# A change to a kernel

A Trainium2 kernel in raw Bass. Each change is traced through the code before it is run; then its result is given, and at the end why.

## The inputs

From the reference program:

~~~python
kernel_name = 'mk_seq_postln_d1_jaxref_r8_00c926'
~~~

The reference program's inputs, by name, type and shape:

~~~text
L0_attn_src: float32 [4, 1024, 128]
L0_attn_ln1_g: float32 [128]
L0_attn_ln1_b: float32 [128]
L0_attn_ln2_g: float32 [128]
L0_attn_ln2_b: float32 [128]
L0_attn_W1: float32 [128, 512]
L0_attn_b1: float32 [512]
L0_attn_W2: float32 [512, 128]
L0_attn_b2: float32 [128]
L0_ffn_w_q: float32 [128, 2048]
L0_ffn_bn_gamma: float32 [2048]
L0_ffn_bn_beta: float32 [2048]
L0_ffn_keys: float32 [8, 32, 2, 128]
L0_ffn_down_embed: float32 [1024, 128]
L0_ffn_up_embed: float32 [1024, 128]
~~~

## The kernel

This version passes the check below. Parts that the changes do not touch are left out, as marked.

~~~python
from contextlib import ExitStack
import concourse.bass as bass
from concourse import mybir
ALU = mybir.AluOpType
ACT = mybir.ActivationFunctionType
AX_X = mybir.AxisListType.X
F32 = mybir.dt.float32
BF16 = mybir.dt.bfloat16
F16 = mybir.dt.float16
P = 128
HEADS = 16
DH = 8
W = 32
WIN = 3 * W
GROUPS = 4
BLOCKS = P // W
VW = 33
FF = 512
FC = FF // P
PK_HEADS = 8
KEYS = 32
TOPK = 8
EXPERTS = KEYS * KEYS
EC = EXPERTS // P
PH = 2 * PK_HEADS
EPS = 1e-5
MASKED = -1e30
FAR = -200.0
SLACK = 2.0 ** -21
RING = 4
TABLES = "natural_log_exp_and_others"
def attention_and_product_keys(nc, x, x_wrapped, ln1_g, ln1_b, ln2_g, ln2_b, w1, b1, w2, b2, w_q, w_qT,
                               gamma, beta, keysT, downT, up, out):
    tokens = x.shape[0]
    NT = tokens // P
    NQ = NT // 4
    TB = 8
    PAIRS = NT // 2
    with ExitStack() as ctx:
        def sb(name, shape, dt=F32):
            return ctx.enter_context(nc.sbuf_tensor(name, shape, dt))
        def sem(name):
            return ctx.enter_context(nc.semaphore(name))
        def two(name, shape, dt=F32):
            return [sb(f"{name}{p}", shape, dt) for p in range(2)]
        def two_sems(name):
            return [sem(f"{name}{p}") for p in range(2)]
        ps = ctx.enter_context(nc.psum_tensor("ps", [P, 8, 512], F32))
# ... lines 49 to 74 left out
        beta_sb = sb("beta_sb", [P, PH])
        downT_sb = sb("downT_sb", [P, EXPERTS])
        up_sb = sb("up_sb", [P, EC, P])
        xT = sb("xT", [P, W + tokens + W])
        kept = sb("kept", [P, tokens])
        x4 = two("x4", [P, 4, P])
# ... lines 81 to 86 left out
        SCORES = GROUPS * BLOCKS * WIN
# ... lines 88 to 118 left out
        c_sim = sb("c_sim", [P, PH * KEYS])
        xT_tile = two("xT_tile", [P, P])
        sim = two("sim", [P, PH, KEYS])
        top = two("top", [P, PH, TOPK])
# ... lines 123 to 197 left out
        xT_staged = sem("xT_staged")
        down_done = sem("down_done")
        gelu_done = sem("gelu_done")
        sim_done = sem("sim_done")
        sim_copied = sem("sim_copied")
        top_done = sem("top_done")
        top_step = sem("top_step")
# ... lines 205 to 214 left out
        partsT_done = sem("partsT_done")
        partsT_copied = sem("partsT_copied")
        grid_done = sem("grid_done")
        gridexp_done = sem("gridexp_done")
# ... lines 219 to 228 left out
        N_WEIGHTS = 15
        block = ctx.enter_context(nc.Block())
        def need(eng, s, n):
            if not isinstance(n, int) or n > 0:
                eng.wait_ge(s, n)
        def hold(eng):
            eng.sem_inc(seq, 1)
        def over_pairs(eng, n, body):
            body(0, True, False)
            with eng.Fori(1, n - 1) as i:
                body(i, False, False)
            body(n - 1, False, True)
        def bcast(ap, dim, n):
            wide = ap.unsqueeze(dim)
            return wide.broadcast_to([n if d == dim else size for d, size in enumerate(wide.shape)])
        def stretch(ap, n):
            return ap.broadcast_to(list(ap.shape[:-1]) + [n])
        def tok(t, n=P):
            return bass.ds(t * P, n)
        @block.sync
        def _(sp):
# ... lines 250 to 252 left out
            for dst, src in (
# ... lines 254 to 256 left out
                (wq_sb[:], w_q), (wqT_sb[:], w_qT), (keysT_sb[:], keysT), (gamma_sb[:], gamma), (beta_sb[:], beta),
                (downT_sb[:], downT), (up_sb[:], up.rearrange("(c p) d -> p c d", p=P)),
            ):
                sp.dma_start(dst, src).then_inc(weights_in, 16)
# ... lines 261 to 265 left out
            def b1_loads(i, first, last):
                for p in range(2):
                    t = 2 * i + p
                    need(sp, v_ready, t - 1)
                    for b in range(BLOCKS):
                        sp.dma_start(v_raw[p][:, b, :], x_wrapped[bass.ds(t * P + b * W, WIN), :]).then_inc(v_in[p], 16)
                    need(sp, r1_done, t - 1)
                    sp.dma_start(x_tile[p][:], x[tok(t), :]).then_inc(x_in[p], 16)
            over_pairs(sp, PAIRS, b1_loads)
            def b2_loads(i, first, last):
                for q in range(2):
                    n = 2 * i + q
                    if first:
                        sp.wait_ge(a_transposed, NQ)
                    need(sp, xlnb_ready, n - 1)
                    sp.dma_start(x4[q][:], x[bass.ds(n * 512, 512), :].rearrange("(a p) d -> p a d", p=P)
                                 ).then_inc(x4_in[q], 16)
            over_pairs(sp, NQ // 2, b2_loads)
            def stores(i, first, last):
                for p in range(2):
                    t = 2 * i + p
                    sp.wait_ge(out_ready, t + 1)
                    sp.dma_start(out[tok(t), :], out_tile[p][:]).then_inc(stored[p], 16)
            over_pairs(sp, PAIRS, stores)
            for p in range(2):
                sp.wait_ge(stored[p], 16 * PAIRS + 16)
        @block.gpsimd
        def _(pool):
            nc.gpsimd.memset(minus_half[:], -0.5)
            nc.gpsimd.memset(ones[:], 1.0)
            nc.gpsimd.memset(zeros[:], 0.0)
            nc.gpsimd.memset(xT[:, 0:W], 0.0)
            nc.gpsimd.memset(xT[:, W + tokens:W + tokens + W], 0.0)
            for q in range(2):
                nc.gpsimd.memset(v_ones[q][:], 1.0)
# ... lines 301 to 313 left out
            def b1_operands(i, first, last):
                for p in range(2):
                    t = 2 * i + p
                    need(pool, scores_done, GROUPS * (t - 1))
                    hold(pool)
                    nc.gpsimd.tensor_copy(window[p][:], xT[:, tok(t, P + 2 * W)]).then_inc(operands_ready, 1)
                    pool.wait_ge(operands_ready, 5 * t + 1)
                    hold(pool)
# ... lines 322 to 325 left out
                    need(pool, v_in[p], 16 * BLOCKS * (i + 1))
                    need(pool, pv_done, GROUPS * (t - 1))
                    hold(pool)
                    nc.gpsimd.tensor_copy(v_ones[p][:, :, :, 0:32].rearrange("p b g d -> p (b g) d"),
                                          v_raw[p][:].rearrange("p b (g d) -> p (b g) d", g=GROUPS)).then_inc(v_ready, 1)
            over_pairs(pool, PAIRS, b1_operands)
            pool.wait_ge(weights_in, 16 * N_WEIGHTS)
            def rsqrt(k):
                pool.wait_ge(var_done, k)
                hold(pool)
                nc.gpsimd.tensor_tensor(rstd[:], var_eps[:], minus_half[:, 0:4], ALU.pow).then_inc(rstd_done, 1)
            def stage_in(n, q, first_pair):
                pool.wait_ge(r1_done, 4 * n + 4)
                need(pool, x1_done, n - 1)
                hold(pool)
                nc.gpsimd.tensor_copy(r1[q][:].rearrange("p a d -> p (a d)"), kept[:, bass.ds(n * 512, 512)]
                                      ).then_inc(r1_staged, 1)
            def side_sums(n, i, q):
                pool.wait_ge(x4_in[q], 16 * (NQ // 2) + 16 * (i + 1))
                need(pool, x3_done, n - 1)
                hold(pool)
                nc.gpsimd.tensor_tensor(x_lnb[q][:], x4[q][:], bcast(ln2_b_all[:], 1, 4), ALU.add
                                        ).then_inc(xlnb_ready, 1)
                pool.wait_ge(x1_done, n + 1)
                need(pool, r2_done, n - 1)
                hold(pool)
                nc.gpsimd.tensor_tensor(x1_b2[q][:], x1[q][:], bcast(b2_all[:], 1, 4), ALU.add
                                        ).then_inc(x1b2_done, 1)
            stage_in(0, 0, True)
            rsqrt(1)
            def b2_pool(i, first, last):
                for q in range(2):
                    n = 2 * i + q
                    if not (last and q == 1):
                        stage_in(n + 1, 1 - q, first)
                        rsqrt(3 * n + 2)
                    side_sums(n, i, q)
                    end = 1 if last and q == 1 else 0
                    rsqrt(3 * n + 3 - end)
                    rsqrt(3 * n + 4 - end)
                    pool.wait_ge(x3_done, n + 1)
                    hold(pool)
                    nc.gpsimd.tensor_copy(kept[:, bass.ds(n * 512, 512)].rearrange("p (a d) -> p a d", a=4),
                                          x3[q][:, :, 0:P]).then_inc(x3_kept, 1)
            over_pairs(pool, NQ // 2, b2_pool)
            pool.wait_ge(c_dve, 5)
            hold(pool)
            nc.gpsimd.tensor_tensor(q_rstd[:], q_var[:], minus_half[:, 0:PH], ALU.pow).then_inc(c_pool, 1)
            pool.wait_ge(x3T_copied, NQ)
            def stage_x(t, p):
                need(pool, down_done, 2 * (t - 1))
                hold(pool)
                nc.gpsimd.tensor_copy(xT_tile[p][:], xT[:, tok(t)]).then_inc(xT_staged, 1)
            def split(t, p):
                pool.wait_ge(top_done, t + 1)
                hold(pool)
                nc.gpsimd.tensor_tensor(sim_rel[:], sim[p][:], stretch(top[p][:, :, 0:1], KEYS), ALU.subtract
                                        ).then_inc(part_step, 1)
                pool.wait_ge(part_step, 3 * t + 1)
                hold(pool)
                nc.gpsimd.tensor_scalar(sim_rel[:], sim_rel[:], FAR, None, ALU.max).then_inc(part_step, 1)
                pool.wait_ge(part_step, 3 * t + 2)
                need(pool, partsT_done, t)
                hold(pool)
                view = parts[:].rearrange("p h (a b) k -> p a b h k", a=2)
                rel = sim_rel[:].rearrange("p (a h) k -> p a h k", a=2)
                nc.gpsimd.tensor_copy(view[:, :, 0], rel).then_inc(part_step, 1)
                pool.wait_ge(part_step, 3 * t + 3)
                hold(pool)
                nc.gpsimd.tensor_tensor(view[:, :, 1], rel, view[:, :, 0], ALU.subtract).then_inc(parts_done, 1)
            def normaliser(t, p):
                pool.wait_ge(bestexp_done, t + 1)
                hold(pool)
                e = best_exp[p]
                nc.gpsimd.tensor_tensor(half_sums[:], e[:, :, 0:4], e[:, :, 4:8], ALU.add).then_inc(z_step, 1)
                pool.wait_ge(z_step, 2 * t + 1)
                hold(pool)
                nc.gpsimd.tensor_tensor(quarter_sums[:], half_sums[:, :, 0:2], half_sums[:, :, 2:4], ALU.add
                                        ).then_inc(z_step, 1)
                pool.wait_ge(z_step, 2 * t + 2)
                hold(pool)
                nc.gpsimd.tensor_tensor(z[:], quarter_sums[:, :, 0], quarter_sums[:, :, 1], ALU.add).then_inc(z_done, 1)
                pool.wait_ge(lnz_done, t + 1)
                need(pool, gridexp_done, PK_HEADS * (t - 1))
                hold(pool)
                nc.gpsimd.tensor_scalar(minus_lnz[p][:], ln_z[:], -1.0, None, ALU.mult).then_inc(minus_lnz_done, 1)
                nc.gpsimd.tensor_scalar(last_arg[:], best[p][:, :, TOPK - 1], 1.0 + SLACK, -SLACK, ALU.mult, ALU.add
                                        ).then_inc(minus_lnz_done, 1)
                pool.wait_ge(minus_lnz_done, 2 * t + 2)
                hold(pool)
                nc.gpsimd.tensor_tensor(last_arg[:], last_arg[:], minus_lnz[p][:], ALU.add).then_inc(args_done, 1)
            stage_x(0, 0)
            stage_x(1, 1)
            split(0, 0)
            normaliser(0, 0)
            split(1, 1)
            def d_pool(i, first, last):
                for p in range(2):
                    t = 2 * i + p
                    if not (first and p == 0):
                        pool.wait_ge(d_var, t)
                        hold(pool)
                        nc.gpsimd.tensor_tensor(rstd4[:], var4[:], minus_half[:, 0:1], ALU.pow).then_inc(d_rstd, 1)
                    if not last:
                        stage_x(t + 2, p)
                    if not (last and p == 1):
                        normaliser(t + 1, 1 - p)
                    if not last:
                        split(t + 2, p)
            over_pairs(pool, PAIRS, d_pool)
            pool.wait_ge(d_var, NT)
            hold(pool)
            nc.gpsimd.tensor_tensor(rstd4[:], var4[:], minus_half[:, 0:1], ALU.pow).then_inc(d_rstd, 1)
        @block.tensor
        def _(pe):
            pe.wait_ge(ident_ready, 2)
            def a_transpose(i, first, last):
                for q in range(2):
                    n = 2 * i + q
                    pe.wait_ge(x4_in[q], 16 * (i + 1))
                    need(pe, a_copied, n - 1)
                    for a in range(4):
                        mm = nc.tensor.transpose(ps[:, q, a * P:(a + 1) * P], x4[q][:, a, :], ident[:])
                    mm.then_inc(a_transposed, 1)
            over_pairs(pe, NQ // 2, a_transpose)
            pe.wait_ge(consts_ready, 6)
            pe.wait_ge(band_ready, 2)
            nc.tensor.matmul(ps[:, 2, 0:WIN], spread4[:], band[:], start=True, stop=True).then_inc(band_spread, 1)
            pe.wait_ge(mask_ready, 3)
            def scores(t, p, mask_at):
                pe.wait_ge(operands_ready, 5 * (t + 1))
                for g in range(GROUPS):
                    if g % 2 == 0:
                        need(pe, shift_done, 2 * (t - 1) + g // 2 + 1)
                        if isinstance(t, int) and t == 0:
                            pe.wait_ge(a_copied, NQ)
                    nc.tensor.matmul(ps[:, g, 0:BLOCKS * WIN], ident_bf[:], mask[:, mask_at], start=True, stop=False,
                                     skip_group_check=True)
                for b in range(BLOCKS):
                    for g in range(GROUPS):
                        rows = slice(32 * g, 32 * g + 32)
                        mm = nc.tensor.matmul(ps[:, g, b * WIN:(b + 1) * WIN], queries[p][rows, b],
                                              window[p][rows, b * W:b * W + WIN], start=False, stop=True,
                                              skip_group_check=True)
                        if b == BLOCKS - 1:
                            mm.then_inc(scores_done, 1)
            def probs_transpose(t, p):
                for g in range(GROUPS):
                    pe.wait_ge(exp_done, 2 * t + g // 2 + 1)
                    need(pe, pt_copied, GROUPS * t + g - 1)
                    if g == 0:
                        need(pe, r1_done, t - 1)
                    for b in range(BLOCKS):
                        mm = nc.tensor.transpose(ps[0:WIN, 4 + g % 2, b * P:(b + 1) * P],
                                                 probs[p][:, g * BLOCKS + b, :], ident[:])
                    mm.then_inc(pt_done, 1)
            def values(t, p):
                pe.wait_ge(v_ready, t + 1)
                for g in range(GROUPS):
                    pe.wait_ge(pt_copied, GROUPS * t + g + 1)
                    if g % 2 == 0:
                        need(pe, norm_done, 2 * (t - 1) + g // 2 + 1)
                    for b in range(BLOCKS):
                        k = (g % 2) * BLOCKS + b
                        mm = nc.tensor.matmul(ps[:, 6 + g // 2, k * VW:(k + 1) * VW], probsT[g][:, b, :],
                                              v_ones[p][:, b, g, :], start=True, stop=True)
                    mm.then_inc(pv_done, 1)
            def attn_out(t, p, copied):
                pe.wait_ge(norm_done, 2 * t + 2)
                pe.wait_ge(pt_copied, copied)
                view = heads_out[p][:].rearrange("p (g b) c -> p b g c", g=GROUPS)
                for b in range(BLOCKS):
                    mm = nc.tensor.matmul(ps[32 * b:32 * b + 32, 4, 0:P], fold4[:], view[:, b], start=True, stop=True)
                mm.then_inc(attn_done, 1)
            def mask_of(r):
                return bass.ds(r * BLOCKS * WIN, BLOCKS * WIN)
            def b1_tile(t, p, r_next, first, last):
                probs_transpose(t, p)
                if not (first and p == 0):
                    attn_out(t - 1, 1 - p, GROUPS * t + 3)
                if not (last and p == 1):
                    scores(t + 1, 1 - p, mask_of(r_next))
                values(t, p)
            scores(0, 0, mask_of(0))
            BP = TB // 2
            for p in range(2):
                b1_tile(p, p, p + 1, True, False)
            with pe.Fori(1, BP) as j:
                b1_tile(2 * j, 0, 2 * j + 1, False, False)
                b1_tile(2 * j + 1, 1, (2 * j + 2) % TB, False, False)
            with pe.Fori(1, NT // TB - 1) as s:
                with pe.Fori(0, BP) as j:
                    b1_tile(s * TB + 2 * j, 0, 2 * j + 1, False, False)
                    b1_tile(s * TB + 2 * j + 1, 1, (2 * j + 2) % TB, False, False)
            with pe.Fori(0, BP - 1) as j:
                b1_tile(NT - TB + 2 * j, 0, 2 * j + 1, False, False)
                b1_tile(NT - TB + 2 * j + 1, 1, 2 * j + 2, False, False)
            for p in range(2):
                b1_tile(NT - 2 + p, p, TB - 1, False, True)
            attn_out(NT - 1, 1, GROUPS * NT)
            pe.wait_ge(weights_in, 16 * N_WEIGHTS)
            pe.wait_ge(shift_done, 2 * NT)
            pe.wait_ge(r1_done, NT)
            pe.wait_ge(norm_done, 2 * NT)
            nc.tensor.matmul(ps[:, 5, 0:P + 1], ident_bf[:], zeros[:], start=True, stop=False,
                             skip_group_check=True)
            def feed_forward(n, q):
                pe.wait_ge(x1_done, n + 1)
                need(pe, x1T_copied, n)
                for a in range(4):
                    mm = nc.tensor.transpose(ps[:, 0, a * P:(a + 1) * P], x1[q][:, a, :], ident[:])
                mm.then_inc(x1T_done, 1)
                pe.wait_ge(x1T_copied, n + 1)
                for c in range(FC):
                    need(pe, relu_done, FC * n + c - 1)
                    nc.tensor.matmul(ps[:, 1 + c % 2, :], w1_sb[:, c * P:(c + 1) * P], x1T[:], start=True, stop=True
                                     ).then_inc(ff1_done, 1)
                pe.wait_ge(relu_done, FC * (n + 1))
                need(pe, r2_done, n)
                for a in range(4):
                    for c in range(FC):
                        mm = nc.tensor.matmul(ps[:, 3, a * P:(a + 1) * P], hidT[:, c, a * P:(a + 1) * P],
                                              w2_sb[:, c, :], start=(c == 0), stop=(c == FC - 1))
                mm.then_inc(ff2_done, 1)
            def result_products(n, q):
                pe.wait_ge(x3_done, n + 1)
                need(pe, x3T_copied, n)
                for a in range(4):
                    mm = nc.tensor.transpose(ps[:, 4, a * P:(a + 1) * P], x3[q][:, a, 0:P], ident[:])
                mm.then_inc(x3T_done, 1)
                for a in range(4):
                    mm = nc.tensor.matmul(ps[:, 5, 0:P + 1], x3[q][:, a, 0:P], x3[q][:, a, :], start=False, stop=True,
                                          skip_group_check=True)
                mm.then_inc(gram_done, 1)
            feed_forward(0, 0)
            def b2_pe(i, first, last):
                for q in range(2):
                    if not (last and q == 1):
                        feed_forward(2 * i + q + 1, 1 - q)
                    result_products(2 * i + q, q)
            over_pairs(pe, NQ // 2, b2_pe)
            pe.wait_ge(c_dve, 1)
            nc.tensor.matmul(ps[0:1, 6, 0:P], cov[:, P:P + 1], ident[:], start=True, stop=True).then_inc(c_pe, 1)
            pe.wait_ge(c_dve, 2)
            nc.tensor.matmul(ps[:, 7, 0:P], mean_row[:], mean_row[:], start=True, stop=True).then_inc(c_pe, 1)
            pe.wait_ge(c_dve, 3)
            pe.wait_ge(x3T_copied, NQ)
            for k in range(PH):
                mm = nc.tensor.matmul(ps[:, k // 3, (k % 3) * (P + 1):(k % 3 + 1) * (P + 1)],
                                      wq_sb[:, k * P:(k + 1) * P], cov[:], start=True, stop=True)
            mm.then_inc(c_pe, 1)
            pe.wait_ge(c_dve, 8)
            for k in range(PH):
                nc.tensor.matmul(ps[:, 6, k * KEYS:(k + 1) * KEYS], wqT_sb[:, k, :], keys_scaled[:, k, :],
                                 start=True, stop=True)
            nc.tensor.matmul(ps[:, 7, :], ones[:], keys_shifted[:].rearrange("p a k -> p (a k)"), start=True, stop=True
                             ).then_inc(c_pe, 1)
            pe.wait_ge(c_dve, 10)
            def down(t, p):
                for half in range(2):
                    if p == 1:
                        pe.wait_ge(gelu_done, 2 * t + half - 1)
                    elif half == 0:
                        need(pe, res_done, t)
                    else:
                        pe.wait_ge(sim_copied, t + 2)
                    for c in range(4 * half, 4 * half + 4):
                        mm = nc.tensor.matmul(ps[:, 6 + half, (c % 4) * P:(c % 4 + 1) * P],
                                              downT_sb[:, c * P:(c + 1) * P], xT_tile[p][:], start=True, stop=True)
                    mm.then_inc(down_done, 1)
            def similarities(t, p):
                pe.wait_ge(xT_staged, t + 1)
                need(pe, partsT_copied, t)
                nc.tensor.matmul(ps[:, 7, :], xT_tile[p][:], w_sim[:], start=True, stop=True).then_inc(sim_done, 1)
            def parts_transpose(t, p):
                pe.wait_ge(parts_done, t + 1)
                pe.wait_ge(sim_copied, t + 1)
                if p == 1:
                    pe.wait_ge(gelu_done, 2 * t + 2)
                bank = ps[:, 7, :].bitcast(F16)
                for h in range(PK_HEADS):
                    mm = nc.tensor.transpose(bank[:, h * P:(h + 1) * P], parts[:, h].rearrange("p a k -> p (a k)"),
                                             ident_h[:])
                mm.then_inc(partsT_done, 1)
            def grid(t, p, h):
                if h == 0:
                    pe.wait_ge(partsT_copied, t + 1)
                need(pe, gridexp_done, PK_HEADS * t + h - 1)
                for half in range(2):
                    mm = nc.tensor.matmul(ps[:, 2 * (h % 2) + half, :], partsT[p][:, h, :],
                                          spread_keys[:, half * 512:(half + 1) * 512], start=True, stop=True)
                mm.then_inc(grid_done, 1)
            def sum_heads(t, h):
                pe.wait_ge(weighed, PK_HEADS * t + h + 1)
                if h == 0:
                    need(pe, gated_done, t)
                for c in range(EC):
                    mm = nc.tensor.matmul(ps[:, 4 + c // 4, (c % 4) * P:(c % 4 + 1) * P],
                                          weights[h % 2][:, c * P:(c + 1) * P], ident[:], is_transpose=True,
                                          start=(h == 0 and c % 4 == 0), stop=(h == PK_HEADS - 1),
                                          skip_group_check=True)
                mm.then_inc(summed, 1)
            def up_projection(t, gelus):
                pe.wait_ge(gated_done, t + 1)
                pe.wait_ge(gelu_done, gelus)
                for c in range(EC):
                    mm = nc.tensor.matmul(ps[:, 6, 0:P], gated[:, c, :], up_sb[:, c, :], start=(c == 0),
                                          stop=(c == EC - 1))
                mm.then_inc(up_done, 1)
            similarities(0, 0)
            parts_transpose(0, 0)
            similarities(1, 1)
            grid(0, 0, 0)
            grid(0, 0, 1)
            def d_pe(i, first, last):
                for p in range(2):
                    t = 2 * i + p
                    more = not (last and p == 1)
                    grid(t, p, 2)
                    grid(t, p, 3)
                    if not (first and p == 0):
                        up_projection(t - 1, 4 * (i + p))
                    sum_heads(t, 0)
                    sum_heads(t, 1)
                    if p == 0:
                        down(t, 0)
                    grid(t, p, 4)
                    sum_heads(t, 2)
                    if p == 0:
                        down(t + 1, 1)
                    grid(t, p, 5)
                    sum_heads(t, 3)
                    if more:
                        parts_transpose(t + 1, 1 - p)
                    grid(t, p, 6)
                    sum_heads(t, 4)
                    if not last:
                        similarities(t + 2, p)
                    grid(t, p, 7)
                    sum_heads(t, 5)
                    for h in range(2):
                        if more:
                            grid(t + 1, 1 - p, h)
                        sum_heads(t, 6 + h)
            over_pairs(pe, PAIRS, d_pe)
            up_projection(NT - 1, 2 * NT)
        @block.scalar
        def _(a):
            def copy(out_ap, in_ap):
                return nc.scalar.activation(out_ap, in_ap, ACT.Copy)
            def a_copy(i, first, last):
                for q in range(2):
                    n = 2 * i + q
                    a.wait_ge(a_transposed, n + 1)
                    copy(xT[:, bass.ds(W + n * 512, 512)], ps[:, q, :]).then_inc(a_copied, 1)
            over_pairs(a, NQ // 2, a_copy)
            def exps(t, p):
                for half in range(2):
                    a.wait_ge(shift_done, 2 * t + half + 1)
                    need(a, pt_done, GROUPS * (t - 2) + 2 * half + 2)
                    s = slice(8 * half, 8 * half + 8)
                    nc.scalar.activation(probs[p][:, s, :], shifted[p][:, s, :], ACT.Exp).then_inc(exp_done, 1)
            def probs_copy(t):
                for g in range(GROUPS):
                    a.wait_ge(pt_done, GROUPS * t + g + 1)
                    need(a, pv_done, GROUPS * (t - 1) + g + 1)
                    copy(probsT[g][:].rearrange("p b i -> p (b i)"), ps[0:WIN, 4 + g % 2, :]).then_inc(pt_copied, 1)
            exps(0, 0)
            def b1_act(i, first, last):
                for p in range(2):
                    probs_copy(2 * i + p)
                    if not (last and p == 1):
                        exps(2 * i + p + 1, 1 - p)
            over_pairs(a, PAIRS, b1_act)
            a.wait_ge(weights_in, 16 * N_WEIGHTS)
            def hidden(n):
                a.wait_ge(x1T_done, n + 1)
                need(a, ff1_done, FC * n)
                copy(x1T[:], ps[:, 0, :]).then_inc(x1T_copied, 1)
                need(a, ff2_done, n)
                for c in range(FC):
                    a.wait_ge(ff1_done, FC * n + c + 1)
                    nc.scalar.activation(hidT[:, c, :], ps[:, 1 + c % 2, :], ACT.Relu, bias=b1_col[:, c:c + 1]
                                         ).then_inc(relu_done, 1)
            def result_copy(n):
                a.wait_ge(x3T_done, n + 1)
                copy(xT[:, bass.ds(n * 512, 512)], ps[:, 4, :]).then_inc(x3T_copied, 1)
            hidden(0)
            def b2_act(i, first, last):
                for q in range(2):
                    if not (last and q == 1):
                        hidden(2 * i + q + 1)
                    result_copy(2 * i + q)
            over_pairs(a, NQ // 2, b2_act)
            def gelus(t, p):
                need(a, gated_done, t - 1)
                for half in range(2):
                    a.wait_ge(down_done, 2 * t + half + 1)
                    nc.scalar.activation(act[p][:, half * 512:(half + 1) * 512], ps[:, 6 + half, :],
                                         ACT.Gelu_apprx_tanh).then_inc(gelu_done, 1)
            def best_exps(t, p):
                a.wait_ge(best_done, t + 1)
                nc.scalar.activation(best_exp[p][:], best[p][:], ACT.Exp).then_inc(bestexp_done, 1)
            def log_z(t):
                a.wait_ge(z_done, t + 1)
                nc.scalar.activation(ln_z[:], z[:], ACT.Ln).then_inc(lnz_done, 1)
            def thresholds(t, p):
                a.wait_ge(args_done, t + 1)
                need(a, weighed, PK_HEADS * (t - 1))
                nc.scalar.activation(threshold[p][:], last_arg[:], ACT.Exp).then_inc(threshold_done, 1)
            def parts_copy(t, p):
                a.wait_ge(partsT_done, t + 1)
                copy(partsT[p][:].rearrange("p h i -> p (h i)"), ps[:, 7, :].bitcast(F16)).then_inc(partsT_copied, 1)
            def grid_exp(t, p, h):
                a.wait_ge(grid_done, PK_HEADS * t + h + 1)
                need(a, weighed, PK_HEADS * t + h + 1 - RING)
                nc.scalar.activation(expgrid[h % RING], ps[:, 2 * (h % 2):2 * (h % 2) + 2, :].rearrange("p a b -> p (a b)"),
                                     ACT.Exp, bias=minus_lnz[p][:, h:h + 1]).then_inc(gridexp_done, 1)
            a.preload_act_table_set(TABLES)
            best_exps(0, 0)
            log_z(0)
            thresholds(0, 0)
            parts_copy(0, 0)
            grid_exp(0, 0, 0)
            grid_exp(0, 0, 1)
            def d_act(i, first, last):
                for p in range(2):
                    t = 2 * i + p
                    more = not (last and p == 1)
                    grid_exp(t, p, 2)
                    grid_exp(t, p, 3)
                    if p == 0:
                        gelus(t, 0)
                        gelus(t + 1, 1)
                        a.preload_act_table_set(TABLES)
                    grid_exp(t, p, 4)
                    if more:
                        best_exps(t + 1, 1 - p)
                    grid_exp(t, p, 5)
                    if more:
                        parts_copy(t + 1, 1 - p)
                        log_z(t + 1)
                    grid_exp(t, p, 6)
                    if more:
                        thresholds(t + 1, 1 - p)
                    grid_exp(t, p, 7)
                    if more:
                        grid_exp(t + 1, 1 - p, 0)
                        grid_exp(t + 1, 1 - p, 1)
            over_pairs(a, PAIRS, d_act)
        @block.vector
        def _(v):
            V = nc.vector
            for p in range(2):
                v.sem_inc(stored[p], 16)
            v.wait_ge(ident_ready, 2)
            V.tensor_reduce(fold4[:], ident[:].rearrange("p (q c) -> p c q", q=4), AX_X, ALU.add).then_inc(consts_ready, 1)
            V.tensor_reduce(quadrant[:], ident[:].rearrange("p (q c) -> p q c", q=4), AX_X, ALU.add
                            ).then_inc(consts_ready, 1)
            V.tensor_reduce(head16[:], ident[:].rearrange("p (h e) -> p h e", e=DH), AX_X, ALU.add
                            ).then_inc(consts_ready, 1)
            V.tensor_copy(spread4[:].rearrange("p (q c) -> p q c", q=4), bcast(ident[0:W, 0:W], 1, 4)
                          ).then_inc(consts_ready, 1)
            V.tensor_copy(ident_bf[:], ident[:]).then_inc(consts_ready, 1)
            v.wait_ge(consts_ready, 5)
            V.tensor_reduce(head_in_group[:], head16[:].rearrange("p (q h) -> p h q", q=4), AX_X, ALU.add
                            ).then_inc(consts_ready, 1)
            V.tensor_copy(ident_h[:], ident[:])
            for q in range(4):
                rows = slice(32 * q, 32 * q + 32)
                one = ident[rows, 32 * q:32 * q + 32]
                V.tensor_copy(spread_keys[rows, :].rearrange("p (i j) -> p i j", i=KEYS),
                              bcast(one, 2, KEYS) if q < 2 else bcast(one, 1, KEYS))
            v.wait_ge(band_spread, 1)
            m = mask[:].rearrange("p (b c) -> p b c", c=WIN)
            V.tensor_copy(m, bcast(ps[:, 2, 0:WIN], 1, TB * BLOCKS)).then_inc(mask_ready, 1)
            v.wait_ge(mask_ready, 1)
            V.memset(m[:, 0, 0:W], MASKED).then_inc(mask_ready, 1)
            V.memset(m[:, TB * BLOCKS - 1, 2 * W:WIN], MASKED).then_inc(mask_ready, 1)
            def shift(t, p):
                for half in range(2):
                    at = 8 * half
                    sc = ps[:, 2 * half:2 * half + 2, 0:BLOCKS * WIN].rearrange("p a (b c) -> p a b c", c=WIN)
                    mx = row_max[p][:, at:at + 8]
                    v.wait_ge(scores_done, GROUPS * t + 2 * half + 2)
                    V.tensor_reduce(mx.rearrange("p (a b) -> p a b", a=2), sc, AX_X, ALU.max).then_inc(max_done, 1)
                    v.wait_ge(max_done, 2 * t + half + 1)
                    need(v, exp_done, 2 * (t - 2) + half + 1)
                    V.tensor_tensor(shifted[p][:, at:at + 8, :].rearrange("p (a b) c -> p a b c", a=2), sc,
                                    bcast(mx.rearrange("p (a b) -> p a b", a=2), 3, WIN), ALU.subtract
                                    ).then_inc(shift_done, 1)
            def normalise(t, p):
                for half in range(2):
                    pv = ps[:, 6 + half, 0:8 * VW].rearrange("p (k c) -> p k c", c=VW)
                    n = 2 * t + half
# ... lines 821 to 831 left out
            def residual(t, i, p):
                v.wait_ge(attn_done, t + 1)
                v.wait_ge(x_in[p], 16 * (i + 1))
                V.tensor_tensor(kept[:, tok(t)], ps[:, 4, 0:P], x_tile[p][:], ALU.add).then_inc(r1_done, 1)
            shift(0, 0)
            def b1_dve(i, first, last):
                for p in range(2):
                    t = 2 * i + p
                    if not (first and p == 0):
                        residual(t - 1, i if p == 1 else i - 1, 1 - p)
                    if not (last and p == 1):
                        shift(t + 1, 1 - p)
                    normalise(t, p)
            over_pairs(v, PAIRS, b1_dve)
            residual(NT - 1, PAIRS - 1, 1)
            v.wait_ge(weights_in, 16 * N_WEIGHTS)
            def layernorm(k, src, dst, chain):
# ... lines 849 to 861 left out
            def ln1(n, q, k):
                v.wait_ge(r1_staged, n + 1)
                layernorm(k, r1[q], y2, ln_step)
                v.wait_ge(ln_step, 2 * n + 1)
                V.tensor_tensor(y2[:], y2[:], bcast(ln1_g_all[:], 1, 4), ALU.mult).then_inc(ln_step, 1)
                v.wait_ge(ln_step, 2 * n + 2)
                need(v, x1b2_done, n - 1)
                need(v, x1T_done, n - 1)
                V.tensor_tensor(x1[q][:], y2[:], bcast(ln1_b_all[:], 1, 4), ALU.add).then_inc(x1_done, 1)
# ... lines 871 to 887 left out
            def b2_dve(i, first, last):
                for q in range(2):
                    n = 2 * i + q
                    end = 1 if last and q == 1 else 0
                    if not end:
                        ln1(n + 1, 1 - q, 3 * n + 2)
                    ln23(n, q, 3 * n + 3 - end)
# ... lines 895 to 924 left out
            v.wait_ge(c_dve, 10)
            def top_keys(t, p):
                v.wait_ge(sim_done, t + 1)
                need(v, part_step, 3 * (t - 2) + 1)
                V.tensor_tensor(sim[p][:].rearrange("p a k -> p (a k)"), ps[:, 7, :], c_sim[:], ALU.add
                                ).then_inc(sim_copied, 1)
                v.wait_ge(sim_copied, t + 1)
                hold(v)
                for k in range(PH):
                    last = V.max(top[p][:, k, :], sim[p][:, k, :])
                last.then_inc(top_done, 1)
            def top_pairs(t, p):
                v.wait_ge(top_done, t + 1)
                V.tensor_tensor(top_rel[p][:], top[p][:], stretch(top[p][:, :, 0:1], TOPK), ALU.subtract
                                ).then_inc(top_step, 1)
                v.wait_ge(top_step, 2 * t + 1)
                V.tensor_tensor(cand, bcast(top_rel[p][:, 0:PK_HEADS, :], 3, TOPK),
                                bcast(top_rel[p][:, PK_HEADS:PH, :], 2, TOPK), ALU.add).then_inc(top_step, 1)
                v.wait_ge(top_step, 2 * t + 2)
                hold(v)
                for h in range(PK_HEADS):
                    last = V.max(best[p][:, h, :], cand[:, h].rearrange("p a b -> p (a b)"))
                last.then_inc(best_done, 1)
            def weigh(t, p, h):
                v.wait_ge(gridexp_done, PK_HEADS * t + h + 1)
                need(v, summed, PK_HEADS * t + h - 1)
                if h == 0:
                    v.wait_ge(threshold_done, t + 1)
                V.scalar_tensor_tensor(weights[h % 2], expgrid[h % RING], threshold[p][:, h:h + 1], expgrid[h % RING],
                                       ALU.is_ge, ALU.mult).then_inc(weighed, 1)
            def gate(t, p):
                v.wait_ge(summed, PK_HEADS * (t + 1))
                v.wait_ge(gelu_done, 2 * t + 2)
                need(v, up_done, t)
                V.tensor_tensor(gated.rearrange("p c i -> p (c i)"), ps[:, 4:6, :].rearrange("p a b -> p (a b)"),
                                act[p], ALU.mult).then_inc(gated_done, 1)
            def last_moments(t):
                v.wait_ge(up_done, t + 1)
                V.tensor_tensor(res4[:], ps[:, 6, 0:P], kept[:, tok(t)], ALU.add).then_inc(res_done, 1)
                v.wait_ge(res_done, t + 1)
                V.bn_stats(stats4[:], res4[:]).then_inc(d_step, 1)
                v.wait_ge(d_step, 2 * t + 1)
                hold(v)
                V.bn_aggr(mom4[:], stats4[:]).then_inc(d_step, 1)
                v.wait_ge(d_step, 2 * t + 2)
                V.tensor_scalar(var4[:], mom4[:, 1:2], EPS, None, ALU.add).then_inc(d_var, 1)
            def last_norm(t, i, p):
                v.wait_ge(d_rstd, t + 1)
                v.wait_ge(stored[p], 16 * i + 16)
                V.tensor_scalar(out_tile[p][:], res4[:], mom4[:, 0:1], rstd4[:], ALU.subtract, ALU.mult
                                ).then_inc(out_ready, 1)
            v.wait_ge(x3_kept, NQ)
            top_keys(0, 0)
            top_pairs(0, 0)
            top_keys(1, 1)
            weigh(0, 0, 0)
            def d_dve(i, first, last):
                for p in range(2):
                    t = 2 * i + p
                    more = not (last and p == 1)
                    before = not (first and p == 0)
                    weigh(t, p, 1)
                    if more:
                        top_pairs(t + 1, 1 - p)
                    if before:
                        last_moments(t - 1)
                    weigh(t, p, 2)
                    weigh(t, p, 3)
                    if before:
                        last_norm(t - 1, i if p == 1 else i - 1, 1 - p)
                    weigh(t, p, 4)
                    weigh(t, p, 5)
                    if not last:
                        top_keys(t + 2, p)
                    weigh(t, p, 6)
                    weigh(t, p, 7)
                    if more:
                        weigh(t + 1, 1 - p, 0)
                    gate(t, p)
            over_pairs(v, PAIRS, d_dve)
            last_moments(NT - 1)
            last_norm(NT - 1, PAIRS - 1, 1)
_OUT = ((4, 1024, 128), "float32")
def kernel(**inputs):
    import numpy as np
    import concourse.bacc as bacc
    from concourse.bass_utils import run_bass_kernel_spmd
    a = {k: np.asarray(v) for k, v in inputs.items()}
    x = a["L0_attn_src"].reshape(4096, 128)
    arrays = {
        "x": x,
        "x_wrapped": np.concatenate([x[-W:], x, x[:W]]),
        "ln1_g": a["L0_attn_ln1_g"], "ln1_b": a["L0_attn_ln1_b"],
        "ln2_g": a["L0_attn_ln2_g"], "ln2_b": a["L0_attn_ln2_b"],
        "w1": a["L0_attn_W1"], "b1": a["L0_attn_b1"].reshape(FC, P).T,
        "w2": a["L0_attn_W2"], "b2": a["L0_attn_b2"],
        "w_q": a["L0_ffn_w_q"], "w_qT": a["L0_ffn_w_q"].reshape(P, PH, P).transpose(2, 1, 0),
        "gamma": a["L0_ffn_bn_gamma"].reshape(PH, P).T, "beta": a["L0_ffn_bn_beta"].reshape(PH, P).T,
        "keysT": a["L0_ffn_keys"].transpose(3, 2, 0, 1).reshape(P, PH, KEYS),
        "downT": a["L0_ffn_down_embed"].T, "up": a["L0_ffn_up_embed"],
    }
    arrays = {f"in_{k}": np.ascontiguousarray(v) for k, v in arrays.items()}
    nc = bacc.Bacc("TRN2", target_bir_lowering=False, num_devices=1)
    args = [nc.dram_tensor(k, v.shape, mybir.dt.from_np(v.dtype), kind="ExternalInput").ap() for k, v in arrays.items()]
    out = nc.dram_tensor("out", (4096, 128), F32, kind="ExternalOutput").ap()
    attention_and_product_keys(nc, *args, out)
    r = run_bass_kernel_spmd(nc, [arrays], core_ids=[0])
    return r.results[0]["out"].reshape(_OUT[0])
~~~

## The check

Each version is built for the chip and then run in the instruction-level simulator with its race detector on. The run must end, and the outputs must be finite and agree with the reference within bounds. A version can fail by a data race, a semaphore race, a deadlock, NaN or inf, wrong values, a read of memory that it has not written, or a refusal by the build. The simulator fills memory that was never written with NaN and refuses most reads of bytes that still belong to an earlier tile.

## Change 1, to the kernel above

~~~diff
--- before.py
+++ after.py
@@ -373,7 +373,7 @@
             nc.gpsimd.tensor_tensor(q_rstd[:], q_var[:], minus_half[:, 0:PH], ALU.pow).then_inc(c_pool, 1)
             pool.wait_ge(x3T_copied, NQ)
             def stage_x(t, p):
-                need(pool, down_done, 2 * (t - 1))
+                need(pool, sim_done, t - 1)
                 hold(pool)
                 nc.gpsimd.tensor_copy(xT_tile[p][:], xT[:, tok(t)]).then_inc(xT_staged, 1)
             def split(t, p):
@@ -581,17 +581,17 @@
             nc.tensor.matmul(ps[:, 7, :], ones[:], keys_shifted[:].rearrange("p a k -> p (a k)"), start=True, stop=True
                              ).then_inc(c_pe, 1)
             pe.wait_ge(c_dve, 10)
-            def down(t, p):
+            def down(t, p, sims=0):
                 for half in range(2):
                     if p == 1:
                         pe.wait_ge(gelu_done, 2 * t + half - 1)
                     elif half == 0:
                         need(pe, res_done, t)
                     else:
-                        pe.wait_ge(sim_copied, t + 2)
+                        pe.wait_ge(sim_copied, sims)
                     for c in range(4 * half, 4 * half + 4):
                         mm = nc.tensor.matmul(ps[:, 6 + half, (c % 4) * P:(c % 4 + 1) * P],
-                                              downT_sb[:, c * P:(c + 1) * P], xT_tile[p][:], start=True, stop=True)
+                                              downT_sb[:, c * P:(c + 1) * P], xT[:, tok(t)], start=True, stop=True)
                     mm.then_inc(down_done, 1)
             def similarities(t, p):
                 pe.wait_ge(xT_staged, t + 1)
@@ -600,8 +600,8 @@
             def parts_transpose(t, p):
                 pe.wait_ge(parts_done, t + 1)
                 pe.wait_ge(sim_copied, t + 1)
-                if p == 1:
-                    pe.wait_ge(gelu_done, 2 * t + 2)
+                if p == 0:
+                    need(pe, gelu_done, 2 * t)
                 bank = ps[:, 7, :].bitcast(F16)
                 for h in range(PK_HEADS):
                     mm = nc.tensor.transpose(bank[:, h * P:(h + 1) * P], parts[:, h].rearrange("p a k -> p (a k)"),
@@ -643,24 +643,24 @@
                     more = not (last and p == 1)
                     grid(t, p, 2)
                     grid(t, p, 3)
+                    if more:
+                        parts_transpose(t + 1, 1 - p)
                     if not (first and p == 0):
                         up_projection(t - 1, 4 * (i + p))
                     sum_heads(t, 0)
+                    grid(t, p, 4)
                     sum_heads(t, 1)
-                    if p == 0:
-                        down(t, 0)
-                    grid(t, p, 4)
+                    if not last:
+                        similarities(t + 2, p)
+                    grid(t, p, 5)
                     sum_heads(t, 2)
                     if p == 0:
+                        down(t, 0, NT if last else t + 3)
+                    sum_heads(t, 3)
+                    if p == 0:
                         down(t + 1, 1)
-                    grid(t, p, 5)
-                    sum_heads(t, 3)
-                    if more:
-                        parts_transpose(t + 1, 1 - p)
                     grid(t, p, 6)
                     sum_heads(t, 4)
-                    if not last:
-                        similarities(t + 2, p)
                     grid(t, p, 7)
                     sum_heads(t, 5)
                     for h in range(2):
@@ -754,20 +754,20 @@
                     more = not (last and p == 1)
                     grid_exp(t, p, 2)
                     grid_exp(t, p, 3)
+                    if more:
+                        parts_copy(t + 1, 1 - p)
+                        best_exps(t + 1, 1 - p)
+                    grid_exp(t, p, 4)
+                    if more:
+                        log_z(t + 1)
+                    grid_exp(t, p, 5)
+                    if more:
+                        thresholds(t + 1, 1 - p)
                     if p == 0:
                         gelus(t, 0)
                         gelus(t + 1, 1)
                         a.preload_act_table_set(TABLES)
-                    grid_exp(t, p, 4)
-                    if more:
-                        best_exps(t + 1, 1 - p)
-                    grid_exp(t, p, 5)
-                    if more:
-                        parts_copy(t + 1, 1 - p)
-                        log_z(t + 1)
                     grid_exp(t, p, 6)
-                    if more:
-                        thresholds(t + 1, 1 - p)
                     grid_exp(t, p, 7)
                     if more:
                         grid_exp(t + 1, 1 - p, 0)
@@ -992,10 +992,10 @@
                     weigh(t, p, 3)
                     if before:
                         last_norm(t - 1, i if p == 1 else i - 1, 1 - p)
+                    if not last:
+                        top_keys(t + 2, p)
                     weigh(t, p, 4)
                     weigh(t, p, 5)
-                    if not last:
-                        top_keys(t + 2, p)
                     weigh(t, p, 6)
                     weigh(t, p, 7)
                     if more:
~~~

### Trace

1. The hunks, in order.
 - `stage_x`: the reuse guard of `xT_tile[p]` goes from `down_done` to `sim_done, t - 1`.
 - `down`: a `sims` argument gives the `sim_copied` count before bank 7; the moving operand becomes `xT[:, tok(t)]`.
 - `parts_transpose`: the gelu wait moves from p == 1 at `2 * t + 2` to p == 0 at `2 * t` (bank 7).
 - `d_pe`: `parts_transpose(t+1)` goes before `up_projection(t-1)`, `similarities(t+2)` after `sum_heads(t, 1)`, and the downs after heads 2 and 3.
 - `d_act`: `parts_copy`, `best_exps`, `log_z` and `thresholds` move earlier, with the gelus after `grid_exp(t, p, 5)`.
 - `d_dve`: `top_keys(t+2)` moves before `weigh(t, p, 4)`.

2. `stage_x`. Is a reader of `xT_tile[p]` left uncovered? `stage_x(t+2)` waits `sim_done >= t+1`, so `similarities(t)` has completed. `down` no longer reads the tile, which leaves `similarities` as its only reader. For t = 0 and 1 the tile has no earlier reader. Closed.

3. The new operand `xT[:, tok(t)]`. Columns t*128 onward come from `copy(xT[:, bass.ds(n * 512, 512)], ps[:, 4, :]).then_inc(x3T_copied, 1)`, the same columns that `stage_x` copies. PE has run `pe.wait_ge(x3T_copied, NQ)` before this phase, and no printed phase D line writes `xT`. It is fp32 in SBUF, [128, 128], as the tile was, and a register offset on a PE operand already occurs in `mask_of`. Legal and written.

4. Bank 7 in a middle trip, t even. PE order: `parts_transpose(t+1, 1)`, `similarities(t+2)`, `down(t, 0)` half 1, `down(t+1, 1)` half 1; then for t+1: `parts_transpose(t+2, 0)`, `similarities(t+3)`.
 - `parts_transpose(t+1)` waits `sim_copied >= t+2`, so DVE has read the sims of t+1.
 - `similarities(t+2)` waits `partsT_copied >= t+2`, so ACT has read the parts of t+1.
 - `down(t)` half 1 waits `sim_copied >= t+3`, so the sims of t+2 are read.
 - `down(t+1)` half 1 waits `gelu_done >= 2(t+1)+1-1 = 2t+2`, both gelus of t.
 - `parts_transpose(t+2, 0)` waits `gelu_done >= 2(t+2) = 2t+4`, both gelus of t+1.
 The chain is complete only because `similarities(t+2)` stands between the transpose and the down.

5. First trip, t = 0. `parts_transpose(1, 1)` waits `parts_done >= 2` and `sim_copied >= 2`, both from pre-loop work. `similarities(2)` waits `partsT_copied >= 2`. `down(0)` waits `sim_copied >= 3`. With `res_done` at 0 skipped, bank 6 was last used in the constants phase, and `pe.wait_ge(c_dve, 10)` precedes it; the printed lines do not show every reader counted there. Bank 7 is ordered here too.

6. Last trip, NT = 32, t = 30, p = 0. `more` is true, so `parts_transpose(31, 1)` writes bank 7. `if not last:` drops `similarities(32)`, and with it the wait `partsT_copied >= 32`. Then `down(30, 0, NT)` half 1 waits `sim_copied >= 32`. That count comes from `top_keys(31, 1)`, in the previous trip; `parts_transpose(31)` itself already waited for it, so this wait orders nothing new. Does anything else place `parts_copy(31, 1)`, ACT's read of `ps[:, 7, :]`, before this write?

7. Each wait of PE between the transpose and half 1, followed back:
 - `up_projection(29, 60)`: `gated_done >= 30` and `gelu_done >= 60`, work of tile 29 or older.
 - `sum_heads(30, 0..2)`: `weighed` up to 243. `weigh(30, 2)` waits `gridexp_done >= 243` and `summed >= 241`.
 - `grid(30, 4)` and `grid(30, 5)`: `gridexp_done >= 243` and `244`. The latter is the end of `grid_exp(30, 3)`, which stands before `parts_copy(31)` on ACT.
 - `down` half 0: `res_done >= 30`, from `last_moments(29)`, which waits on `up_done`. DVE work ahead of it, `top_pairs(31)`, waits on `top_done` from the previous trip.
 - `last_norm(29)` comes after `weigh(30, 3)`, so it is outside the chain; its `d_rstd` is made by Pool before `normaliser(31)` anyway.
 The first ACT increments after the copy are `bestexp_done` 32 and `gridexp_done` 245. Nothing in the chain needs either. `partsT_copied >= 32` is waited for only by `grid(31, 1, 0)`, later on PE.

8. So the write by `down(30)` half 1 and the read by `parts_copy(31)` share bank 7 and all partitions, with no ordering. The Trainium skill's PSUM page says that TensorE writing and ScalarE reading one bank and quadrant must be held apart by a semaphore, and that the hardware does not arbitrate. The engines have separate instruction streams, so position in the two listings gives no order. In the old order the last transpose came after both downs and waited `gelu_done >= 2*31+2 = 64`, so this gap is new.

9. ACT order. Can `thresholds(t+1)` before the gelus stall everything? It needs `args_done >= t+2`, whose Pool chain needs `bestexp_done`, `lnz_done` and `gridexp_done >= 8t`, all issued earlier on ACT. `grid_exp(t, 5)` needs `grid(t, 5)`, behind `similarities(t+2)`, which needs `xT_staged >= t+3`; Pool stages that before `normaliser(t+1)`. The gelus need `down`, which waits on `sim_copied >= t+3` from DVE after `weigh(t, 3)` and `last_norm(t-1)`, both reachable. No cycle appears. Exps before the gelus use the set still loaded; the later ones follow the preload.

10. `top_keys(t+2)` earlier. It overwrites `sim[p]` after `part_step >= 3t+1`, the subtraction in `split(t)` that reads both `sim[p]` and `top[p]`. `top_pairs(t)` ended its reads of `top_rel` sources in earlier trips on DVE: its `top_step` waits are met before `best`. Closed.

11. `act[p]`: `gelus(t)` waits `gated_done >= t-1` and `gelus(t+1)` waits `>= t`, so the gates that read those halves are done. Bank 6: `up_projection` waits both gelus, and `down(t)` waits `res_done >= t`. Closed.

12. Weighing. The loops should run to their end without a stall. The expected fault is the missing order in the last pair: `down(30)` half 1 against `parts_copy(31)` on bank 7. On many schedules the copy may come first and leave correct values, but a detector that follows semaphore order should report the pair whatever the timing. Forecast: a data race on PSUM bank 7, ahead of any wrong value.

Verdict before the run: it fails with a data race (chance of passing: 7 in 100).

### Result

The version failed with a data race.

~~~text
PsumBankConflict: PSUM bank conflict (core 0): PE WRITE(ps) and the earlier Activation READ(ps) both use PSUM bank 7, partitions 0-31, and nothing orders them: the earlier instruction is Activation instruction #677 and engine PE is only synchronized with Activation instructions through #676.
Prior Instruction I-3752 : ACT Activation wait:S[partsT_done]>=32 out=[dt.float16@partsT1_set:[[1024, 128], [1, 1024]]] in=[dt.float16@ps_set+7168:[[8192, 128], [1, 1024]], 0, 1, 0] func=ActivationFunctionType.Copy  update:S[partsT_copied]++1
Current Instruction I-2987 :  PE Matmult wait:S[sim_copied]>=32 out=[dt.float32@ps_set+3584:[[4096, 128], [1, 128]]] in=[dt.float32@xT_set+3840:[[4160, 128], [1, 128]], dt.float32@downT_sb_set+512:[[1024, 128], [1, 128]]] start_tensor_calc=True stop_tensor_calc=True tile_size=(128, 128) tile_position=(0, 0) 
~~~

## Trying a fix

Steps 6 to 8 found this fault: I-3752, Activation #677, is `parts_copy(31, 1)`; I-2987 is `down(30, 0, NT)` half 1, waiting `sim_copied` >= 32, with PE ordered only through #676. The repair must supply `partsT_copied` >= t + 2, best at that write.

~~~diff
--- before.py
+++ after.py
@@ -590,4 +590,5 @@
                     else:
                         pe.wait_ge(sim_copied, sims)
+                        pe.wait_ge(partsT_copied, t + 2)
                     for c in range(4 * half, 4 * half + 4):
                         mm = nc.tensor.matmul(ps[:, 6 + half, (c % 4) * P:(c % 4 + 1) * P],
~~~

`parts_copy(t + 1)` raises `partsT_copied` to t + 2, so at t = 30 the wait for 32 puts the bank 7 read before the write. Earlier trips already wait for that count in `similarities(t + 2)`. ACT issues the copy before the gelus and its input transpose precedes `down` on PE, so no cycle forms. `down(31, 1)` follows on PE. What remains is a hidden fault later in the last pair or in the final values, which seems unlikely. Chance of passing: 93 in 100.

The patched version passed the check.

The pass confirms that the added wait closes the gap, though the patched version was not run on a chip. It cures the fault. Before the last pair it adds no order, since `similarities(t + 2)` has already waited for that count. It gives up only a possible overlap in the last pair, where half 1 now waits for the copy. The wait could also stand in `d_pe`, in an `else` of `if not last:`, but only for p == 0: at t = 31 the count t + 2 is 33, which `partsT_copied` never reaches, and PE would hang. The try's "must" is too strict: any wait of PE that implies the completion of `parts_copy(31)` would order the write, and `partsT_copied` is the direct one.

## Why change 1 failed

The deciding rule is on the Trainium skill's PSUM page: two engines on one bank and quadrant need a semaphore between them. Before the change the last transpose followed both downs on PE, so no write to bank 7 came after it. A chip would be harmed if the two overlap, with a `PSUM_COLLISION` error and wrong data read. A late copy could also read down products as `partsT`.

The trace in hindsight. The forecast of a data race was right. Steps 6 and 7 decided it: the skipped `similarities(32)`, then every remaining PE wait followed back to ACT work older than the copy. Their counts hold, as does the old wait of 64 in step 8. Step 10 is inexact where it says "in earlier trips": for odd t, `top_pairs(t)` runs in the same trip as `top_keys(t + 2)`, in its p == 0 half. It is still earlier on DVE, so the step's conclusion stands.

Step 5 left bank 6 in the first trip partly to left-out lines. The patched version keeps the stage order of the change, so its pass settles in the simulator that doubt and those of steps 9 to 11 over a stall, `sim[p]`, `act[p]` and bank 6.

To carry over. When a reordering of raw Bass code makes a conditional call carry the wait that frees a PSUM bank, trace the trip in which that call is skipped and check that the next writer of the bank is still ordered after the last reader's completion, by that reader's own count or by another wait that implies it.
